# An 8-bit staging tile, written on VectorE and read back on ScalarE at kernel start, ordered through the existing `v_ones` semaphore

A Trainium2 kernel in raw Bass, reviewed for correctness before it was run.

## The reference

~~~python
import numpy as np
import jax
import jax.numpy as jnp
def _softmax(x, axis=-1):
    return jax.nn.softmax(x, axis=axis)
def _gelu(x):
    return jax.nn.gelu(x, approximate=True)
def _silu(x):
    return jax.nn.silu(x)
def _sigmoid(x):
    return jax.nn.sigmoid(x)
def _layernorm(x, axis=-1, eps=1e-05):
    m = jnp.mean(x, axis=axis, keepdims=True)
    v = jnp.var(x, axis=axis, keepdims=True)
    return (x - m) / jnp.sqrt(v + eps)
def _scatter_add(tgt, idx, src, axis=0):
    return tgt.at[idx].add(src)
def _segment_sum(src, seg, n):
    return jax.ops.segment_sum(src, seg, n)
kernel_name = 'mk_seq_postln_d2_jaxref_r8_b075c5'
def setup_inputs(seed: int=0):
    np.random.seed(seed)
    _w = jnp.asarray
    def _L0_attn_setup():
        import jax, jax.numpy as jnp
        import numpy as np
        import math
        D_MODEL = 256
        NUM_HEAD = 16
        HEAD_DIM = D_MODEL // NUM_HEAD
        def _trunc_normal(key, shape, std):
            return jax.random.truncated_normal(key, -3.0, 3.0, shape, dtype=jnp.float32) * std
        key = jax.random.key(seed)
        kx, kp, ko = jax.random.split(key, 3)
        b, s = (4, 256)
        x = jax.random.normal(kx, (b, s, D_MODEL), dtype=jnp.float32)
        sigma_p = math.sqrt(2.0 / (D_MODEL + 3 * D_MODEL))
        w_project = _trunc_normal(kp, (3 * D_MODEL, D_MODEL), sigma_p)
        sigma_o = math.sqrt(2.0 / (D_MODEL + D_MODEL))
        w_out = _trunc_normal(ko, (D_MODEL, D_MODEL), sigma_o)
        return {'x': x, 'w_project': w_project, 'w_out': w_out}
    _L0_attn_in = _L0_attn_setup()
    def _L0_ffn_setup():
        import jax, jax.numpy as jnp
        import numpy as np
        HIDDEN = 256
        INTER = 704
        B, S = (2, 256)
        def _ternary(key, shape):
            return jax.random.randint(key, shape, -1, 2).astype(jnp.float32)
        key = jax.random.key(seed)
        ks = jax.random.split(key, 7)
        x = jax.random.normal(ks[0], (B, S, HIDDEN), dtype=jnp.float32)
        gate_w = _ternary(ks[1], (INTER, HIDDEN))
        up_w = _ternary(ks[2], (INTER, HIDDEN))
        down_w = _ternary(ks[3], (HIDDEN, INTER))
        gate_s = jax.random.uniform(ks[4], (INTER,), minval=0.01, maxval=0.1, dtype=jnp.float32)
        up_s = jax.random.uniform(ks[5], (INTER,), minval=0.01, maxval=0.1, dtype=jnp.float32)
        down_s = jax.random.uniform(ks[6], (HIDDEN,), minval=0.01, maxval=0.1, dtype=jnp.float32)
        return {'x': x, 'gate_w': gate_w, 'up_w': up_w, 'down_w': down_w, 'gate_s': gate_s, 'up_s': up_s, 'down_s': down_s}
    _L0_ffn_in = _L0_ffn_setup()
    def _L1_attn_setup():
        import jax, jax.numpy as jnp
        import numpy as np
        HIDDEN = 256
        HEADS = 16
        HEAD_DIM = HIDDEN // HEADS
        key = jax.random.key(seed)
        ks = jax.random.split(key, 9)
        B, S = (2, 256)
        x = jax.random.normal(ks[0], (B, S, HIDDEN), dtype=jnp.float32)
        scale = 1.0 / np.sqrt(HIDDEN)
        Wq = jax.random.normal(ks[1], (HIDDEN, HIDDEN), dtype=jnp.float32) * scale
        Wk = jax.random.normal(ks[2], (HIDDEN, HIDDEN), dtype=jnp.float32) * scale
        Wv = jax.random.normal(ks[3], (HIDDEN, HIDDEN), dtype=jnp.float32) * scale
        Wo = jax.random.normal(ks[4], (HIDDEN, HIDDEN), dtype=jnp.float32) * scale
        bq = jnp.zeros((HIDDEN,), dtype=jnp.float32)
        bk = jnp.zeros((HIDDEN,), dtype=jnp.float32)
        bv = jnp.zeros((HIDDEN,), dtype=jnp.float32)
        bo = jnp.zeros((HIDDEN,), dtype=jnp.float32)
        return {'x': x, 'Wq': Wq, 'bq': bq, 'Wk': Wk, 'bk': bk, 'Wv': Wv, 'bv': bv, 'Wo': Wo, 'bo': bo}
    _L1_attn_in = _L1_attn_setup()
    def _L1_ffn_setup():
        import jax, jax.numpy as jnp
        import numpy as np
        D_MODEL = 256
        D_EXPERT = 1024
        EPS = 1e-08
        def ternary_quant(w):
            scale = jnp.mean(jnp.abs(w)) + EPS
            q = jnp.clip(jnp.round(w / scale), -1.0, 1.0) * scale
            return w + jax.lax.stop_gradient(q - w)
        key = jax.random.key(seed)
        k_x, k_up, k_gate, k_down = jax.random.split(key, 4)
        std_in = 1.0 / np.sqrt(D_MODEL)
        std_exp = 1.0 / np.sqrt(D_EXPERT)
        return {'x': jax.random.normal(k_x, (4, 256, D_MODEL), dtype=jnp.float32), 'W_up': jax.random.normal(k_up, (D_EXPERT, D_MODEL), dtype=jnp.float32) * std_in, 'W_gate': jax.random.normal(k_gate, (D_EXPERT, D_MODEL), dtype=jnp.float32) * std_in, 'W_down': jax.random.normal(k_down, (D_MODEL, D_EXPERT), dtype=jnp.float32) * std_exp}
    _L1_ffn_in = _L1_ffn_setup()
    _d = {'L0_attn_x': _L0_attn_in['x'], 'L0_attn_w_project': _L0_attn_in['w_project'], 'L0_attn_w_out': _L0_attn_in['w_out'], 'L0_ffn_gate_w': _L0_ffn_in['gate_w'], 'L0_ffn_up_w': _L0_ffn_in['up_w'], 'L0_ffn_down_w': _L0_ffn_in['down_w'], 'L0_ffn_gate_s': _L0_ffn_in['gate_s'], 'L0_ffn_up_s': _L0_ffn_in['up_s'], 'L0_ffn_down_s': _L0_ffn_in['down_s'], 'L1_attn_Wq': _L1_attn_in['Wq'], 'L1_attn_bq': _L1_attn_in['bq'], 'L1_attn_Wk': _L1_attn_in['Wk'], 'L1_attn_bk': _L1_attn_in['bk'], 'L1_attn_Wv': _L1_attn_in['Wv'], 'L1_attn_bv': _L1_attn_in['bv'], 'L1_attn_Wo': _L1_attn_in['Wo'], 'L1_attn_bo': _L1_attn_in['bo'], 'L1_ffn_W_up': _L1_ffn_in['W_up'], 'L1_ffn_W_gate': _L1_ffn_in['W_gate'], 'L1_ffn_W_down': _L1_ffn_in['W_down']}
    _x0 = _d['L0_attn_x']
    _d['L0_attn_x'] = jax.random.normal(jax.random.fold_in(jax.random.key(seed), 1), (4, 256, 256), dtype=_x0.dtype)
    del _x0
    return _d
def reference(L0_attn_x, L0_attn_w_project, L0_attn_w_out, L0_ffn_gate_w, L0_ffn_up_w, L0_ffn_down_w, L0_ffn_gate_s, L0_ffn_up_s, L0_ffn_down_s, L1_attn_Wq, L1_attn_bq, L1_attn_Wk, L1_attn_bk, L1_attn_Wv, L1_attn_bv, L1_attn_Wo, L1_attn_bo, L1_ffn_W_up, L1_ffn_W_gate, L1_ffn_W_down):
    def _L0_attn_ref(x, w_project, w_out):
        import jax, jax.numpy as jnp
        import numpy as np
        import math
        D_MODEL = 256
        NUM_HEAD = 16
        HEAD_DIM = D_MODEL // NUM_HEAD
        def _trunc_normal(key, shape, std):
            return jax.random.truncated_normal(key, -3.0, 3.0, shape, dtype=jnp.float32) * std
        b, s, d = x.shape
        qkv = jnp.einsum('bsd,od->bso', x, w_project)
        qkv = qkv.reshape(b, s, 3, NUM_HEAD, HEAD_DIM)
        qkv = jnp.transpose(qkv, (2, 0, 3, 1, 4))
        q, k, v = (qkv[0], qkv[1], qkv[2])
        att = jnp.einsum('bhqd,bhkd->bhqk', q, k) / math.sqrt(HEAD_DIM)
        causal = jnp.triu(jnp.ones((s, s), dtype=bool), k=1)
        att = jnp.where(causal[None, None, :, :], jnp.float32(-1000000000.0), att)
        att = jax.nn.softmax(att, axis=-1)
        out = jnp.einsum('bhqk,bhkd->bhqd', att, v)
        out = jnp.transpose(out, (0, 2, 1, 3)).reshape(b, s, d)
        return jnp.einsum('bsd,od->bso', out, w_out)
    def _L0_ffn_ref(x, gate_w, up_w, down_w, gate_s, up_s, down_s):
        import jax, jax.numpy as jnp
        import numpy as np
        HIDDEN = 256
        INTER = 704
        B, S = (2, 256)
        def _ternary(key, shape):
            return jax.random.randint(key, shape, -1, 2).astype(jnp.float32)
        b, s, h = x.shape
        xf = x.reshape(b * s, h)
        g = jnp.einsum('th,ih->ti', xf, gate_w) * gate_s
        u = jnp.einsum('th,ih->ti', xf, up_w) * up_s
        hdn = jax.nn.silu(g) * u
        out = jnp.einsum('ti,hi->th', hdn, down_w) * down_s
        return out.reshape(b, s, -1)
    def _L1_attn_ref(x, Wq, bq, Wk, bk, Wv, bv, Wo, bo):
        import jax, jax.numpy as jnp
        import numpy as np
        HIDDEN = 256
        HEADS = 16
        HEAD_DIM = HIDDEN // HEADS
        B, S, H = x.shape
        nh, hd = (HEADS, HEAD_DIM)
        q = (x @ Wq.T + bq).reshape(B, S, nh, hd).transpose(0, 2, 1, 3)
        k = (x @ Wk.T + bk).reshape(B, S, nh, hd).transpose(0, 2, 1, 3)
        v = (x @ Wv.T + bv).reshape(B, S, nh, hd).transpose(0, 2, 1, 3)
        scores = jnp.einsum('bhqd,bhkd->bhqk', q, k) / np.sqrt(hd)
        causal = jnp.tril(jnp.ones((S, S), dtype=bool))
        scores = jnp.where(causal[None, None], scores, -jnp.inf)
        probs = jax.nn.softmax(scores, axis=-1)
        attn = jnp.einsum('bhqk,bhkd->bhqd', probs, v)
        y = attn.transpose(0, 2, 1, 3).reshape(B, S, H)
        return y @ Wo.T + bo
    def _L1_ffn_ref(x, W_up, W_gate, W_down):
        import jax, jax.numpy as jnp
        import numpy as np
        D_MODEL = 256
        D_EXPERT = 1024
        EPS = 1e-08
        def ternary_quant(w):
            scale = jnp.mean(jnp.abs(w)) + EPS
            q = jnp.clip(jnp.round(w / scale), -1.0, 1.0) * scale
            return w + jax.lax.stop_gradient(q - w)
        wu = ternary_quant(W_up)
        wg = ternary_quant(W_gate)
        wd = ternary_quant(W_down)
        up = jnp.einsum('bsd,ed->bse', x, wu)
        gate = jnp.einsum('bsd,ed->bse', x, wg)
        hidden = jax.nn.silu(up) * gate
        return jnp.einsum('bse,de->bsd', hidden, wd)
    x = L0_attn_x
    x = _layernorm(x + _L0_attn_ref(x, L0_attn_w_project, L0_attn_w_out), axis=-1)
    x = _layernorm(x + _L0_ffn_ref(x, L0_ffn_gate_w, L0_ffn_up_w, L0_ffn_down_w, L0_ffn_gate_s, L0_ffn_up_s, L0_ffn_down_s), axis=-1)
    x = _layernorm(x + _L1_attn_ref(x, L1_attn_Wq, L1_attn_bq, L1_attn_Wk, L1_attn_bk, L1_attn_Wv, L1_attn_bv, L1_attn_Wo, L1_attn_bo), axis=-1)
    x = _layernorm(x + _L1_ffn_ref(x, L1_ffn_W_up, L1_ffn_W_gate, L1_ffn_W_down), axis=-1)
    return x
_drawn_inputs = setup_inputs
def setup_inputs(seed=0):
    import zlib
    import numpy as np
    out = dict(_drawn_inputs(seed))
    spreads = {'L1_attn_bq': (0.0, 0.418),
     'L1_attn_bk': (0.0, 0.8),
     'L1_attn_bv': (0.0, 0.1),
     'L1_attn_bo': (0.0, 0.1)}
    factors = {}
    for name, (base, spread) in spreads.items():
        noise = np.random.default_rng([zlib.crc32(name.encode()), seed]).standard_normal(out[name].shape)
        drawn = base * np.exp(spread * noise) if base else spread * noise
        out[name] = jnp.asarray(drawn.astype(out[name].dtype))
    for name, factor in factors.items():
        out[name] = (out[name] * factor).astype(out[name].dtype)
    return out
~~~

## The kernel before

This version passed the check below.

Parts that the change does not touch are left out, as marked.

~~~python
import struct
from contextlib import ExitStack
import concourse.bass as bass
from concourse import mybir
fp32 = mybir.dt.float32
f32r = mybir.dt.float32r
bf16 = mybir.dt.bfloat16
ALU = mybir.AluOpType
ACT = mybir.ActivationFunctionType
NB, T, D = 4, 256, 256
H, HD = 16, 16
NS = 8
P = 128
KT = D // P
TT = T // P
INTER = 704
MT0 = -(-INTER // P)
FULL0 = INTER // P
REST = INTER - FULL0 * P
TILES0 = 2 * FULL0 + 1
EXPERT = 1024
MT1 = EXPERT // P
EPS = 1e-5
QEPS = 1e-8
SC = 1.0 / HD ** 0.5
NEG = -3.0e38
NGI = 4
SLOTS = 3
MASKED_BY_PE = 3
WARM = 11
HALVES = 1
HH = H // HALVES
SH = NS // HALVES
MINUS_PAIR = struct.unpack("<f", struct.pack("<I", 0xBF80BF80))[0]
NHID = 3
Q_BLOCKS = (0, 0, 1, 0, 1, 2)
K_BLOCKS = (0, 1, 0, 2, 1, 0)
KP = len(Q_BLOCKS) * HD
CONSTS = 10
PREP0 = 7
PREP1 = 4
TERN = 6
TENSOR_STEPS = """
# ... lines 44 to 59 left out
SCALAR_STEPS = """
# ... lines 61 to 76 left out
VECTOR_STEPS = """
# ... lines 78 to 90 left out
GPSIMD_STEPS = """
# ... lines 92 to 100 left out
SYNC_STEPS = """
# ... lines 102 to 108 left out
BANKS = """
# ... lines 110 to 125 left out
def program(nc, x_nat, x_tr, a0, f0gu, f0dn, gs, us, ds_row, a1, bqk, bv, bo_row, f1, out):
# ... lines 127 to 133 left out
        assert all(r == [q for q in run if q in r] for r in runs), kind
        count.update({q: n + 1 for n, q in enumerate(run)})
    def nth(step, l=0, b=0, i=0):
        return count[(step, l, b, i)]
    st_steps = [q for q in order if q[0] == "ST"]
    of_residual = [q for q in dve_order if q[0] in ("O", "D", "LN")]
    assert all(q[1:3] == (2 * p[1] + (p[0] == "D"), p[2]) for p, q in zip(of_residual[::2], of_residual[1::2]))
    def ln_of(step, l, b):
        return nth("LN", 2 * l + (step == "D"), b)
    batches = [(l, b) for l in range(2) for b in range(NB)]
    def nb_of(l, b):
        return NB * l + b
    def users(l, b):
        return batches[max(0, nb_of(l, b) - SLOTS):max(0, nb_of(l, b) - SLOTS + 1)]
    def stacked_by(l, b):
        return 96 * (nb_of(l, b) // SLOTS + 1)
    def before_of(l, b):
        return batches[nb_of(l, b) - 1:nb_of(l, b)] if nb_of(l, b) else []
    ctx = ExitStack()
    with ctx:
        def sb(name, shape, dt=fp32):
            return ctx.enter_context(nc.sbuf_tensor(name, shape, dt))
        def sem(name):
            return ctx.enter_context(nc.semaphore(name))
        x = sb("x", [P, NB * TT, D])
        xT_hi = sb("xT_hi", [P, KT, NB * T], f32r)
        xT_lo = sb("xT_lo", [P, KT, NB * T], f32r)
        ident = sb("ident", [P, P])
        mask = sb("mask", [P, 384])
        ones = sb("ones", [P, P])
        ident_b = sb("ident_b", [P, P], bf16)
        above = sb("above", [P, P], bf16)
        raw = sb("raw", [P, 2048])
        wa_hi = sb("wa_hi", [P, KT, 4 * D], f32r)
        wa_lo = sb("wa_lo", [P, KT, 4 * D], f32r)
        gu_hi = sb("gu_hi", [P, KT * TILES0 * P], f32r)
        gu_lo = sb("gu_lo", [P, KT * TILES0 * P], f32r)
        dn = sb("dn", [P, 2 * MT0 * D], f32r)
        qk_bias = sb("qk_bias", [P, 4])
        bv_c = sb("bv_c", [P, KT])
        bv_hi = sb("bv_hi", [P, KT, P], f32r)
        bv_lo = sb("bv_lo", [P, KT, P], f32r)
        bo_b = sb("bo_b", [P, D])
        gs_c = sb("gs_c", [P, MT0])
        us_c = sb("us_c", [P, MT0])
        half_gs = sb("half_gs", [P, MT0])
        gain = sb("gain", [P, MT0])
        ds_b = sb("ds_b", [P, D])
        part_of = [[[sb(f"{name}_part{n}_{m}", [P, 2 * T], bf16) for n in range(3)] for name in "qk"] for m in range(2)]
        left = [sb(f"{name}_left", [P, 2 * T]) for name in "qk"]
        q_stack = [sb(f"q_stack{n}", [P, H, T], bf16) for n in range(SLOTS)]
        k_stack = [sb(f"k_stack{n}", [P, H, T], bf16) for n in range(SLOTS)]
        v_aug = [sb(f"v_aug{n}", [P, TT, H, 2 * HD]) for n in range(SLOTS)]
        masked = sb("masked", [P, 2, T + P], bf16)
        row_max = [[sb(f"row_max{n}_{a}", [P, 2, P]) for a in range(HALVES)] for n in range(2)]
        block_max = [sb(f"block_max{n}", [P, H, 4]) for n in range(2)]
        maxT_hi = [sb(f"maxT_hi{n}", [HH, T], bf16) for n in range(2)]
        maxT_lo = [sb(f"maxT_lo{n}", [HH, T], bf16) for n in range(2)]
        probs_all = sb("probs", [P, 4 * 2 * (T + P)])
        probs = [probs_all[:, n * 2 * (T + P):(n + 1) * 2 * (T + P)].rearrange("p (j t) -> p j t", j=2) for n in range(4)]
        xT_raw = probs_all[:, 0:KT * T].rearrange("p (k t) -> p k t", k=KT)
        u_sb = sb("u_sb", [P, NGI, T])
        den_inv = sb("den_inv", [P, 2, H])
        y = sb("y", [P, TT, D])
        yT_hi = sb("yT_hi", [P, KT, T], f32r)
        yT_lo = sb("yT_lo", [P, KT, T], f32r)
        res = [sb(f"res{n}", [P, TT, D]) for n in range(2)]
        stats = [sb(f"stats{n}", [P, TT, 6]) for n in range(2)]
        mv = [sb(f"mv{n}", [P, TT, 2]) for n in range(2)]
        rstd = [sb(f"rstd{n}", [P, TT]) for n in range(2)]
        minus_half = sb("minus_half", [P, TT])
        th = [sb(f"th{n}", [P, 512]) for n in range(2)]
        hf = [sb(f"hf{n}", [P, 512]) for n in range(2)]
# ... lines 207 to 216 left out
        pairs = [ctx.enter_context(nc.psum_tensor(f"pair{n}", [P, 2, 512], fp32)) for n in range(4)]
# ... lines 218 to 224 left out
        bias_in = sem("bias_in")
        q_stacked = [sem(f"q_stacked{n}") for n in range(SLOTS)]
        k_stacked = [sem(f"k_stacked{n}") for n in range(SLOTS)]
        max_rows = [sem(f"max_rows{n}") for n in range(2)]
        stored = sem("stored")
        minus_rows = sem("minus_rows")
        v_ones = sem("v_ones")
        consts = sem("consts")
        ident_done = sem("ident_done")
        gains = sem("gains")
# ... lines 235 to 324 left out
        def _(sp):
# ... lines 326 to 332 left out
            for step, l, b, i in sp_order:
# ... lines 334 to 366 left out
                if step in ("QK", "MID", "LO"):
                    n = nb_of(l, b) % SLOTS
                    stack, stacked, blocks = ((q_stack[n], q_stacked[n], Q_BLOCKS),
                                              (k_stack[n], k_stacked[n], K_BLOCKS))[i]
# ... lines 371 to 378 left out
                if step in ("MX", "ML"):
                    n = nth("MX", l, b, i)
                    row, done, part = (KP, maxT_hi_done, maxT_hi) if step == "MX" else (KP + 1, maxT_done, maxT_lo)
                    sp.wait_ge(done, n)
                    sp.dma_start(q_stack[nb_of(l, b) % SLOTS][row:row + 1, HH * i:HH * (i + 1), :].rearrange("p h t -> p (h t)"),
                                 part[n % 2][:, :]).then_inc(max_rows[n % 2], 16)
                if step == "LN" and l == 3:
# ... lines 386 to 389 left out
        def _(pe):
# ... lines 391 to 398 left out
            def tokens_by_features(o, a_hi, a_lo, base, cols):
# ... lines 400 to 405 left out
                return last
            pe.wait_ge(consts, 1)
            for _ in range(WARM):
                nc.tensor.matmul(pairs[3][:, 1, 0:P], ones[:, :], ones[:, :], start=True, stop=True)
            for step, l, b, i in order:
# ... lines 411 to 442 left out
                if step == "S":
                    q, k = q_stack[nb_of(l, b) % SLOTS], k_stack[nb_of(l, b) % SLOTS]
                    if i == 0:
                        pe.wait_ge(q_stacked[nb_of(l, b) % SLOTS], stacked_by(l, b))
                        pe.wait_ge(k_stacked[nb_of(l, b) % SLOTS], stacked_by(l, b))
                    if nb_of(l, b) < MASKED_BY_PE:
                        if b == 0 and i == 0:
                            pe.wait_ge(consts, CONSTS)
                        for j in range(2):
                            o, h = take(key, j), 2 * i + j
# ... lines 453 to 457 left out
                    for j in range(2):
                        o, h = take(key, j), 2 * i + j
                        nc.tensor.matmul(o[:, 0:T], q[0:KP, h, P:T], k[0:KP, h, :], start=True, stop=True)
                        nc.tensor.matmul(o[:, T:T + P], q[0:KP, h, 0:P], k[0:KP, h, 0:P],
                                         start=True, stop=True).then_inc(s_mm, 1)
                if step == "MX":
                    if nb_of(l, b) < MASKED_BY_PE:
                        pe.wait_ge(max_joined, nth("MX", l, b, i))
                    else:
                        pe.wait_ge(max_taken, 2 * nth("S", l, b, SH * (i + 1) - 1))
                    pe.wait_ge(consts, CONSTS)
                    o = take(key)
                    for qt in range(2):
                        last = nc.tensor.transpose(o[:, qt * P:(qt + 1) * P], row_max[b % 2][i][:, qt, :], ident[:, :])
                    last.then_inc(mx_mm, 1)
                if step == "ST":
                    q, k = q_stack[nb_of(l, b) % SLOTS], k_stack[nb_of(l, b) % SLOTS]
                    if i % SH == 0:
                        n = nth("MX", l, b, i // SH)
                        pe.wait_ge(max_rows[n % 2], 32 * ((n + 1) // 2))
                        pe.wait_ge(minus_rows, SLOTS)
                    o = take(key)
                    for j in range(2):
                        r, h = slice(0, KP + 2), 2 * i + j
                        nc.tensor.matmul(first_keys(o[:, j, 0:T + P]), k[r, h, 0:P],
                                         q[r, h, :].rearrange("p (c t) -> p c t", t=P), start=True, stop=True)
                        last = nc.tensor.matmul(o[:, j, P:T], k[r, h, P:T], q[r, h, P:T],
                                                start=True, stop=True)
                    last.then_inc(st_mm, 1)
                if step == "PV":
                    pe.wait_ge(probs_done, nth("ST", l, b, 2 * i + 1))
                    if i == 0:
                        pe.wait_ge(v_done, nth("V", l, b))
                        pe.wait_ge(v_ones, SLOTS)
                    o = take(key)
                    for kt in range(TT):
                        for g in range(4):
                            s, j = 2 * i + g // 2, g % 2
                            pr = probs[(nth("ST", l, b, s) - 1) % 4]
                            oo, v = o[32 * g:32 * g + 32, kt * P:T], v_aug[nb_of(l, b) % SLOTS][:, kt, 8 * j + s, :]
                            if kt == 0:
                                last = nc.tensor.matmul(oo.rearrange("p (c t) -> p c t", t=P), v, first_keys(pr[:, j, :]),
                                                        start=True, stop=False)
                            else:
                                last = nc.tensor.matmul(oo, v, pr[:, j, P:T], start=False, stop=True)
                    last.then_inc(pv_mm, 1)
                if step == "UT":
                    pe.wait_ge(u_done, nth("PV", l, b, NGI - 1))
                    for qt in range(TT):
                        o = take(key, qt)
                        for gi in range(NGI):
                            last = nc.tensor.transpose(o[:, gi * P:(gi + 1) * P], u_sb[:, gi, qt * P:(qt + 1) * P],
                                                       ident[:, :])
                        last.then_inc(ut_mm, 1)
                if step == "YT":
                    pe.wait_ge(y_done, 2 * nth("UT", l, b))
                    o = take(key)
                    for kt in range(KT):
                        for tt in range(TT):
                            last = nc.tensor.transpose(o[:, kt * T + tt * P:kt * T + (tt + 1) * P],
                                                       y[:, tt, kt * P:(kt + 1) * P], ident[:, :])
                    last.then_inc(yt_mm, 1)
                if step == "O":
                    pe.wait_ge(yT_done, nth("YT", l, b))
                    if l == 0:
                        pe.wait_ge(wa0_lo, 4)
                    else:
# ... lines 525 to 566 left out
                                    last = nc.tensor.matmul(o, w[:, c:c + P], x_lo, start=False, stop=(kt == KT - 1))
                    last.then_inc(gu_mm, 1)
                if step == "D":
                    nmt = (MT0, MT1)[l]
                    n = nth("HI", l, b, i)
                    if b == 0 and l == 0 and i == 0:
                        pe.wait_ge(w_lo, PREP0)
                    if b == 0 and l == 1 and i == 0:
                        pe.wait_ge(tern_done, 12)
                    pe.wait_ge(hl_done, n)
                    o = take(key) if i == 0 else place(key)
                    h_hi, h_lo = hidden[(n - 1) % NHID]
                    for tt in range(TT):
                        tok = slice(tt * P, (tt + 1) * P)
                        oo = o[:, tt, 0:D]
                        for a in range(2):
                            kt = 2 * i + a
                            w = dn[:, kt * D:(kt + 1) * D]
                            if l == 0:
                                last = three(oo, h_hi[:, a, tok], h_lo[:, a, tok], w,
                                             dn[:, (MT0 + kt) * D:(MT0 + kt + 1) * D], kt == 0, kt == nmt - 1)
                            else:
                                nc.tensor.matmul(oo, h_hi[:, a, tok], w, start=(kt == 0), stop=False)
                                last = nc.tensor.matmul(oo, h_lo[:, a, tok], w, start=False, stop=(kt == nmt - 1))
                    last.then_inc(d_mm, 1)
                if step == "TERN" and i % TERN == 1:
                    m = i // TERN
                    pe.wait_ge(abs_done, 4 * (m + 1))
                    nc.tensor.matmul(take(key)[:, 0:4], ones[:, :], abs_sum[:, m, :],
                                     start=True, stop=True).then_inc(sum_mm, 1)
        @block.scalar
        def _(act):
            act.dma_start(xT_raw[:, :, :], x_tr).then_inc(xT_in, 16)
            for step, l, b, i in act_order:
                key = (step, l, b, i)
                if step == "PREPA":
                    c = slice(i * D, (i + 1) * D)
                    act.wait_ge(a0_in[i], 16)
                    nc.scalar.activation(wa_hi[:, :, c], raw_a[:, :, c], ACT.Copy).then_inc(wa0_hi, 1)
                if step == "XPARTS":
                    if b == 0:
                        act.wait_ge(xT_in, 16)
                    else:
                        act.wait_ge(xi_mm, nth("XI", 0, b))
                    nc.scalar.activation(xT_hi[:, :, xcols(b)], first_x(b), ACT.Copy).then_inc(xT_hi_done, 1)
                if step == "QK":
                    k_ = nth("QK", l, b, i)
                    if nb_of(l, b) > 1:
                        q = batches[nb_of(l, b) - 2]
                        act.wait_ge((q_stacked, k_stacked)[i][nb_of(*q) % SLOTS], stacked_by(*q))
                    if l == 1 and b == 0:
                        act.wait_ge(bias_in, 48)
                    dst = part_of[nb_of(l, b) % 2][i][0]
                    act.wait_ge(qk_mm, k_)
                    if l == 0:
                        last = nc.scalar.activation(dst[:, :], place(key)[:, :], ACT.Copy)
                    else:
                        for j in range(2):
                            last = nc.scalar.activation(dst[:, j * T:(j + 1) * T], place(key)[:, j * T:(j + 1) * T],
                                                        ACT.Identity, bias=qk_bias[:, 2 * i + j:2 * i + j + 1])
                    last.then_inc(qk_hi, 1)
                if step == "SPLIT":
                    act.wait_ge(qk_left, nth("SPLIT", l, b, i))
                    nc.scalar.activation(part_of[nb_of(l, b) % 2][i][1][:, :], left[i][:, :], ACT.Copy).then_inc(qk_mid, 1)
                if step == "V":
                    act.wait_ge(v_mm, nth("V", l, b))
                    if users(l, b):
                        act.wait_ge(pv_mm, nth("PV", *users(l, b)[0], NGI - 1))
                    nc.scalar.activation(v_aug[nb_of(l, b) % SLOTS][:, :, :, 0:HD].rearrange("p t h d -> p (t h) d"),
                                         place(key)[:, :].rearrange("p (th d) -> p th d", d=HD),
                                         ACT.Copy).then_inc(v_done, 1)
                if step == "MX":
                    n = nth("MX", l, b, i)
                    act.wait_ge(mx_mm, n)
                    if n > 2:
                        act.wait_ge(max_rows[n % 2], 32 * ((n - 1) // 2))
                    nc.scalar.activation(maxT_hi[n % 2][:, :], place(key)[0:HH, 0:T], ACT.Copy).then_inc(maxT_hi_done, 1)
                if step == "ST":
                    n = nth("ST", l, b, i)
# ... lines 646 to 653 left out
                if step == "PV":
                    act.wait_ge(pv_mm, nth("PV", l, b, i))
                    if i == 0 and (l, b) != (0, 0):
                        act.wait_ge(ut_mm, 2 * nth("UT", *batches[batches.index((l, b)) - 1]))
                    nc.scalar.activation(u_sb[:, i, :], place(key)[:, 0:T], ACT.Copy).then_inc(u_done, 1)
                if step == "YT":
                    for q in before_of(l, b):
                        act.wait_ge(o_mm, nth("O", *q))
                    act.wait_ge(yt_mm, nth("YT", l, b))
                    nc.scalar.activation(yT_hi[:, :, :], place(key)[:, :].rearrange("p (k t) -> p k t", k=KT),
                                         ACT.Copy).then_inc(yT_hi_done, 1)
                if step == "XT":
                    act.wait_ge(xt_mm, nth("XT", l, b))
                    nc.scalar.activation(xT_hi[:, :, xcols(b)], place(key)[:, :].rearrange("p (k t) -> p k t", k=KT),
                                         ACT.Copy).then_inc(xT_hi_done, 1)
                if step == "GU":
                    n = nth("GU", l, b, i)
# ... lines 671 to 684 left out
                if step == "HI":
# ... lines 686 to 689 left out
                    nc.scalar.activation(hidden[(n - 1) % NHID][0][:, :, :],
                                         hf[n % 2][:, :].rearrange("p (a t) -> p a t", a=2), ACT.Copy).then_inc(hh_done, 1)
                if step == "PREP0":
                    if i < 4:
                        src, dst = part_of_gate_up(i)
                        act.wait_ge(*raw_landed(i))
                        nc.scalar.activation(gu_hi[:, dst], raw[:, src], ACT.Copy).then_inc(w_hi, 1)
                    else:
                        k_ = i - 4
                        act.wait_ge(dn_scaled, k_ + 1)
                        nc.scalar.activation(dn[:, k_ * 512:(k_ + 1) * 512], piece[i % 2][:, :], ACT.Copy).then_inc(w_hi, 1)
                if step == "PREP1":
                    c = slice(i * D, (i + 1) * D)
# ... lines 703 to 705 left out
                    nc.scalar.activation(wa_hi[:, :, c], raw_of(PREP0 + i, 512).rearrange("p (k n) -> p k n", k=KT),
                                         ACT.Copy).then_inc(w_hi, 1)
                if step == "TERN" and i % TERN == 0:
                    m = i // TERN
                    act.wait_ge(f1_in, 16 * (m + 1))
                    for k_ in range(4):
                        if m or k_:
                            act.wait_ge(abs_done, 4 * m + k_)
                        nc.scalar.activation(junk[:, :], raw[:, k_ * 512:(k_ + 1) * 512], ACT.Abs,
                                             accum_out=abs_sum[:, m, k_:k_ + 1]).then_inc(abs_done, 1)
        @block.vector
        def _(dve):
            links = [0]
            def link(ins):
                links[0] += 1
                ins.then_inc(dve_own, 1)
                dve.wait_ge(dve_own, links[0])
            def residual(step, l, b, gain_ap=None):
                n = ln_of(step, l, b)
                k_ = n % 2
                xb = x[:, TT * b:TT * (b + 1), :]
                o = place((step, l, b, 0))
                o = o[:, :, 0:D] if step == "D" else o[:, :].rearrange("p (t d) -> p t d", t=TT)
                if gain_ap is None:
                    ins = nc.vector.tensor_tensor(res[k_][:, :, :], o, xb, ALU.add)
                else:
                    ins = nc.vector.scalar_tensor_tensor(res[k_][:, :, :], o, gain_ap, xb, ALU.mult, ALU.add)
                ins.then_inc(res_done, 1)
                dve.wait_ge(res_done, n)
                for tt in range(TT):
                    last = nc.vector.bn_stats(stats[k_][:, tt, :], res[k_][:, tt, :])
                link(last)
                for tt in range(TT):
                    last = nc.vector.bn_aggr(mv[k_][:, tt, :], stats[k_][:, tt, :])
                link(last)
                nc.vector.tensor_scalar(mv[k_][:, :, 1], mv[k_][:, :, 1], EPS, None, ALU.add).then_inc(var_done, 1)
            for step, l, b, i in dve_order:
                key = (step, l, b, i)
                if step == "PREPA":
                    c = slice(i * D, (i + 1) * D)
                    dve.wait_ge(wa0_hi, i + 1)
                    nc.vector.tensor_tensor(wa_lo[:, :, c], raw_a[:, :, c], wa_hi[:, :, c].bitcast(fp32),
                                            ALU.subtract).then_inc(wa0_lo, 1)
                if step == "XPARTS":
                    dve.wait_ge(xT_hi_done, b + 1)
                    nc.vector.tensor_tensor(xT_lo[:, :, xcols(b)], first_x(b),
                                            xT_hi[:, :, xcols(b)].bitcast(fp32), ALU.subtract).then_inc(xT_done, 1)
                if step == "SCALES":
                    dve.wait_ge(scales_in, 48)
                    nc.vector.tensor_scalar(half_gs[:, :], gs_c[:, :], 0.5, None, ALU.mult).then_inc(gains, 1)
                    dve.wait_ge(gains, 1)
                    nc.vector.tensor_tensor(gain[:, :], half_gs[:, :], us_c[:, :], ALU.mult).then_inc(gains, 1)
                    dve.wait_ge(bias_in, 48)
                    bv_all = bv_c[:, :].unsqueeze(2).broadcast_to([P, KT, P])
                    nc.vector.tensor_copy(bv_hi[:, :, :], bv_all).then_inc(bias_split, 1)
                    dve.wait_ge(bias_split, 1)
                    nc.vector.tensor_tensor(bv_lo[:, :, :], bv_all, bv_hi[:, :, :].bitcast(fp32),
                                            ALU.subtract).then_inc(bias_split, 1)
                if step == "CB":
                    dve.wait_ge(shift_mm, 1)
                    nc.vector.tensor_tensor(bo_b[:, :], place(key)[:, 0:D], bo_b[:, :], ALU.add).then_inc(shift_done, 1)
                if step == "QK":
                    k_ = nth("QK", l, b, i)
                    dve.wait_ge(qk_hi, k_)
                    if k_ > 2:
                        dve.wait_ge(qk_lo, k_ - 2)
                    src, first = place(key), part_of[nb_of(l, b) % 2][i][0]
                    if l == 0:
                        last = nc.vector.tensor_tensor(left[i][:, :], src[:, :], first[:, :], ALU.subtract)
                    else:
                        for j in range(2):
                            c = slice(j * T, (j + 1) * T)
                            last = nc.vector.scalar_tensor_tensor(left[i][:, c], src[:, c], qk_bias[:, 2 * i + j:2 * i + j + 1],
                                                                  first[:, c], ALU.add, ALU.subtract)
                    last.then_inc(qk_left, 1)
                if step == "S":
                    if nth("S", l, b, i) == 1:
                        dve.wait_ge(consts, CONSTS)
                    if i % SH == 0 and nb_of(l, b) > 1 and nb_of(l, b) >= MASKED_BY_PE:
                        dve.wait_ge(mx_mm, nth("MX", l, b, i // SH) - 2 * HALVES)
                    for j in range(2):
                        n = 2 * nth("S", l, b, i) - 1 + j
                        dve.wait_ge(s_mm, n)
                        if nb_of(l, b) < MASKED_BY_PE:
                            nc.vector.tensor_reduce(block_max[b % 2][:, 2 * i + j, 1:4],
                                                    place(key, j)[:, 0:3 * P].rearrange("p (c t) -> p c t", t=P),
                                                    mybir.AxisListType.X, ALU.max).then_inc(max_taken, 1)
                            continue
                        if n > 2:
                            dve.wait_ge(max_taken, n - 2)
                        o, h = place(key, j), 2 * i + j
                        nc.vector.tensor_tensor_reduce(out=masked[:, j, 0:T], in0=o[:, 0:T], in1=mask[:, 0:T], scale=1.0,
                                                       scalar=NEG, op0=ALU.add, op1=ALU.max,
                                                       accum_out=row_max[b % 2][i // SH][:, 1, h % HH:h % HH + 1])
                        nc.vector.tensor_tensor_reduce(out=masked[:, j, T:T + P], in0=o[:, T:T + P], in1=mask[:, T:T + P],
                                                       scale=1.0, scalar=NEG, op0=ALU.add, op1=ALU.max,
                                                       accum_out=row_max[b % 2][i // SH][:, 0, h % HH:h % HH + 1]).then_inc(max_taken, 1)
                if step == "MB":
# ... lines 804 to 806 left out
                    nc.vector.tensor_reduce(row_max[b % 2][i][:, :, 0:HH],
                                            block_max[b % 2][:, HH * i:HH * (i + 1), :].rearrange("p h (q c) -> p q h c", c=2),
                                            mybir.AxisListType.X, ALU.max).then_inc(max_joined, 1)
                if step == "MX":
                    n = nth("MX", l, b, i)
# ... lines 812 to 814 left out
                    nc.vector.tensor_tensor(maxT_lo[n % 2][:, :], place(key)[0:HH, 0:T], maxT_hi[n % 2][:, :],
                                            ALU.subtract).then_inc(maxT_done, 1)
                if step == "UT":
                    for q in before_of(l, b):
# ... lines 819 to 828 left out
                if step == "YT":
                    dve.wait_ge(yT_hi_done, nth("YT", l, b))
                    nc.vector.tensor_tensor(yT_lo[:, :, :], place(key)[:, :].rearrange("p (k t) -> p k t", k=KT),
                                            yT_hi[:, :, :].bitcast(fp32), ALU.subtract).then_inc(yT_done, 1)
                if step == "O":
                    dve.wait_ge(o_mm, nth("O", l, b))
# ... lines 835 to 842 left out
                if step == "LN":
                    n = nth("LN", l, b)
                    dve.wait_ge(rstd_done, n)
                    for tt in range(TT):
                        ins = nc.vector.tensor_scalar(x[:, TT * b + tt, :], res[n % 2][:, tt, :], mv[n % 2][:, tt, 0:1],
                                                      rstd[n % 2][:, tt:tt + 1], ALU.subtract, ALU.mult)
                    ins.then_inc(ln_done, 1)
                if step == "XT":
                    dve.wait_ge(xT_hi_done, NB + nth("XT", l, b))
                    nc.vector.tensor_tensor(xT_lo[:, :, xcols(b)], place(key)[:, :].rearrange("p (k t) -> p k t", k=KT),
                                            xT_hi[:, :, xcols(b)].bitcast(fp32), ALU.subtract).then_inc(xT_done, 1)
                if step == "GU":
                    n = nth("GU", l, b, i)
# ... lines 856 to 881 left out
                if step == "TERN" and i % TERN == 1:
                    m = i // TERN
                    c = slice(m, m + 1)
                    dve.wait_ge(sum_mm, m + 1)
                    link(nc.vector.tensor_reduce(total[:, c], place(key)[:, 0:4], mybir.AxisListType.X, ALU.add))
                    link(nc.vector.tensor_scalar(scale[:, c], total[:, c], 1.0 / (D * EXPERT), QEPS, ALU.mult, ALU.add))
                    nc.vector.tensor_scalar(half[:, c], scale[:, c], 0.5, None, ALU.mult)
# ... lines 889 to 893 left out
                if step == "TERN" and i % TERN >= 2:
# ... lines 895 to 900 left out
                    nc.vector.scalar_tensor_tensor(dst, raw[:, c], half[:, m:m + 1], below_of[n % 2][:, :],
                                                   ALU.is_gt, ALU.subtract).then_inc(tern_done, 1)
        @block.gpsimd
        def _(pool):
            pool.memset(ones[:, :], 1.0).then_inc(consts, 1)
            pool.memset(ident[:, :], 0.0).then_inc(pool_own, 1)
            pool.memset(ident_b[:, :], 0.0).then_inc(pool_own, 1)
            pool.memset(above[:, :], 0.0).then_inc(pool_own, 1)
            pool.memset(mask[:, :], 0.0).then_inc(pool_own, 1)
            pool.memset(minus_half[:, :], -0.5).then_inc(consts, 1)
            for n in range(2):
                pool.memset(block_max[n][:, :, 0:1], NEG).then_inc(consts, 1)
                for a in range(HALVES):
                    pool.memset(row_max[n][a][:, :, HH:P], 0.0).then_inc(consts, 1)
            pool.wait_ge(pool_own, 4)
            pool.affine_select(out=ident[:, :], in_=ident[:, :], compare_op=ALU.not_equal, fill=1.0, base=0,
                               pattern=[[-1, P]], channel_multiplier=1).then_inc(ident_done, 1)
            pool.affine_select(out=ident_b[:, :], in_=ident_b[:, :], compare_op=ALU.not_equal, fill=1.0, base=0,
                               pattern=[[-1, P]], channel_multiplier=1).then_inc(consts, 1)
            pool.affine_select(out=above[:, :], in_=above[:, :], compare_op=ALU.is_ge, fill=NEG, base=0,
                               pattern=[[-1, P]], channel_multiplier=1).then_inc(consts, 1)
            pool.affine_select(out=mask[:, 0:T], in_=mask[:, 0:T], compare_op=ALU.is_ge, fill=NEG, base=P,
                               pattern=[[-1, T]], channel_multiplier=1).then_inc(consts, 1)
            pool.affine_select(out=mask[:, T:T + P], in_=mask[:, T:T + P], compare_op=ALU.is_ge, fill=NEG, base=0,
                               pattern=[[-1, P]], channel_multiplier=1).then_inc(consts, 1)
            pool.wait_ge(consts, CONSTS)
            pool.wait_ge(ident_done, 1)
            for n in range(SLOTS):
                pool.memset(k_stack[n][KP:KP + 2, :, :].bitcast(fp32), MINUS_PAIR).then_inc(minus_rows, 1)
            pool.wait_ge(minus_rows, SLOTS)
            for step, l, b, i in pool_order:
                if step == "VONES":
                    for n in range(SLOTS):
                        pool.memset(v_aug[n][:, :, :, HD:2 * HD], 1.0).then_inc(v_ones, 1)
                if step == "SPLIT":
                    pool.wait_ge(qk_mid, nth("SPLIT", l, b, i))
                    pool.tensor_tensor(part_of[nb_of(l, b) % 2][i][2][:, :], left[i][:, :], part_of[nb_of(l, b) % 2][i][1][:, :],
                                       ALU.subtract).then_inc(qk_lo, 1)
                if step == "ST":
                    n = nth("ST", l, b, i)
# ... lines 941 to 944 left out
                if step == "LN":
                    n = nth("LN", l, b)
                    pool.wait_ge(var_done, n)
                    pool.tensor_tensor(rstd[n % 2][:, :], mv[n % 2][:, :, 1], minus_half[:, :], ALU.pow).then_inc(rstd_done, 1)
                if step == "XC":
                    pool.wait_ge(shift_done, 1)
# ... lines 951 to 954 left out
                if step == "HI":
                    n = nth("HI", l, b, i)
                    pool.wait_ge(hh_done, n)
                    pool.tensor_tensor(hidden[(n - 1) % NHID][1][:, :, :], hf[n % 2][:, :].rearrange("p (a t) -> p a t", a=2),
                                       hidden[(n - 1) % NHID][0][:, :, :].bitcast(fp32), ALU.subtract).then_inc(hl_done, 1)
                if step == "PREP0":
                    pool.wait_ge(w_hi, i + 1)
                    if i < 4:
                        src, dst = part_of_gate_up(i)
                        last = pool.tensor_tensor(gu_lo[:, dst], raw[:, src], gu_hi[:, dst].bitcast(fp32), ALU.subtract)
                    else:
                        k_ = i - 4
# ... lines 967 to 969 left out
                if step == "PREP1":
                    c = slice(i * D, (i + 1) * D)
                    pool.wait_ge(w_hi, PREP0 + i + 1)
                    pool.tensor_tensor(wa_lo[:, :, c], raw_of(PREP0 + i, 512).rearrange("p (k n) -> p k n", k=KT), wa_hi[:, :, c].bitcast(fp32),
                                       ALU.subtract).then_inc(w_lo, 1)
                if step == "TERN" and i % TERN >= 2:
                    m, c, _ = ternary_piece(i)
# ... lines 977 to 981 left out
_OUT = (NB, T, D)
def kernel(**inputs):
# ... lines 984 to 1022 left out
    aps = [nc.dram_tensor(k, v.shape, fp32, kind="ExternalInput").ap() for k, v in arrays.items()]
    out = nc.dram_tensor("out", (P, NB * TT, D), fp32, kind="ExternalOutput").ap()
# ... lines 1025 to 1029 left out
~~~

## The change

The change adds a small int8 SBUF tile, `st8`, and exercises it once before the main step loops. VectorE writes it with the same compare-and-subtract form that the ternary weights use, taking `mask` and `minus_half` as ready-made operands. ScalarE then widens 256 columns of it to fp32 in `u_sb`, which the attention overwrites later. Both instructions report on `v_ones`, and the PE's wait before its first PV rises by two to cover them, so the layer results stay as they were.

~~~diff
--- before.py
+++ after.py
@@ -163,8 +163,9 @@
         ones = sb("ones", [P, P])
         ident_b = sb("ident_b", [P, P], bf16)
         above = sb("above", [P, P], bf16)
         raw = sb("raw", [P, 2048])
+        st8 = sb("st8", [P, 512], mybir.dt.int8)
         wa_hi = sb("wa_hi", [P, KT, 4 * D], f32r)
         wa_lo = sb("wa_lo", [P, KT, 4 * D], f32r)
         gu_hi = sb("gu_hi", [P, KT * TILES0 * P], f32r)
         gu_lo = sb("gu_lo", [P, KT * TILES0 * P], f32r)
@@ -487,9 +488,9 @@
                 if step == "PV":
                     pe.wait_ge(probs_done, nth("ST", l, b, 2 * i + 1))
                     if i == 0:
                         pe.wait_ge(v_done, nth("V", l, b))
-                        pe.wait_ge(v_ones, SLOTS)
+                        pe.wait_ge(v_ones, SLOTS+2)
                     o = take(key)
                     for kt in range(TT):
                         for g in range(4):
                             s, j = 2 * i + g // 2, g % 2
@@ -596,8 +597,10 @@
                                      start=True, stop=True).then_inc(sum_mm, 1)
         @block.scalar
         def _(act):
             act.dma_start(xT_raw[:, :, :], x_tr).then_inc(xT_in, 16)
+            act.wait_ge(v_ones, 1)
+            nc.scalar.activation(u_sb[:,0,:], st8[:,0:256], ACT.Copy).then_inc(v_ones, 1)
             for step, l, b, i in act_order:
                 key = (step, l, b, i)
                 if step == "PREPA":
                     c = slice(i * D, (i + 1) * D)
@@ -738,8 +741,10 @@
                 for tt in range(TT):
                     last = nc.vector.bn_aggr(mv[k_][:, tt, :], stats[k_][:, tt, :])
                 link(last)
                 nc.vector.tensor_scalar(mv[k_][:, :, 1], mv[k_][:, :, 1], EPS, None, ALU.add).then_inc(var_done, 1)
+            dve.wait_ge(consts, CONSTS)
+            nc.vector.scalar_tensor_tensor(st8[:,0:384], mask[:, :], minus_half[:, 0:1], mask[:,:], ALU.is_gt, ALU.subtract).then_inc(v_ones, 1)
             for step, l, b, i in dve_order:
                 key = (step, l, b, i)
                 if step == "PREPA":
                     c = slice(i * D, (i + 1) * D)
~~~

## The check

The check is the build for the chip, then a run in the instruction-level simulator with its race detector on. The run must end, and the outputs must be finite and agree with the reference within bounds. The ways it can end:

A. it passes
B. a data race: two accesses to the same memory (SBUF, PSUM or DRAM) that nothing orders, a PSUM bank conflict among them
C. a semaphore race: a wait that different increments can meet, or an increment or clear that is not ordered with a wait and can change what the wait sees
D. deadlock or hang: instructions wait on each other for ever, whether the build finds the cycle, the simulator stops, or the run times out
E. NaN or inf turns up in an output or on the way
F. wrong values: finite, but they differ from the reference by more than the check allows
G. a read of memory that was never written or still holds another tile's data, or an access out of bounds
H. the build refuses the kernel: no space, an operand or instruction that the hardware rules do not allow, or a check of the builder such as low-precision accumulation
I. the chip stops the program with an error

## The review, before the run

**Inputs of the new VectorE instruction.** It reads `mask[:, :]` (384 columns) and `minus_half[:, 0:1]`, both written by Pool. The guard is `dve.wait_ge(consts, CONSTS)` with `CONSTS = 10`. The `consts` increments are `ones` 1, `minus_half` 1, `block_max` 2, `row_max` 2 (`HALVES = 1`), `ident_b` 1, `above` 1 and `mask` 2, which sum to 10. The full count covers both mask halves. The mask memset is ordered before its selects by `pool_own`.

**`st8`.** VectorE writes columns 0:384 and ScalarE reads 0:256, so no unwritten byte is read. The order is the VectorE increment of `v_ones` against `act.wait_ge(v_ones, 1)`.

**`v_ones`, the place that deserves the least trust.** It now has three producers: VectorE 1, ScalarE 1, and Pool 3 in `VONES`. The PE waits for `SLOTS+2` = 5, which is the exact total, so that wait is unambiguous.

The ScalarE wait for 1 is weaker, because a Pool memset in `VONES` could also meet it. Pool's preamble has no wait on VectorE or ScalarE. If `VONES` were the first entry of `pool_order`, the wait would be ambiguous and the read of `st8` unordered.

Most other Pool steps with visible waits depend on later ScalarE work: `SPLIT` on `qk_mid`, `PREP0` and `PREP1` on `w_hi`, `HI` on `hh_done`. `LN` and `XC` wait on later VectorE work. If a ScalarE-dependent step comes before `VONES`, Pool's increments follow the ScalarE wait causally and the ambiguity is gone.

The list is not shown. `VONES` is a scheduled step, while the `minus_rows` memsets stay in the preamble. That suggests it was moved behind early `SPLIT` work, but no visible line proves it.

**`u_sb`.** The early ScalarE write to `u_sb[:,0,:]` meets the later PV write of the same columns. That PV write waits for `pv_mm`. The PE issues the first PV only after `v_ones` reaches 5, which includes completion of the early activation, so the two writes are ordered. PE reads in `UT` wait for `u_done`. A hidden alias of `u_sb` in the omitted lines would be a risk, but none is shown.

**Deadlock.** ScalarE now blocks at its start on VectorE, which blocks on Pool's constants. Pool's constant section waits only on its own semaphores. The xT load is issued before the new ScalarE wait. No cycle appears.

**Numerics.** Where `mask` is 0 the result is 1 − 0 = 1. Where it is −3e38 the result is 0 + 3e38, finite in fp32 but far outside int8. The converted byte is arbitrary or saturated. ScalarE reads an integer, so no NaN can arise, and the values are overwritten before the PE reads `u_sb`. Outputs are unaffected unless the simulator rejects the out-of-range cast.

**Operand rules.** Both SBUF tensor inputs and the pointer scalar start at partition 0, so the quadrants agree. The skill's VectorE page lists 1-byte integers among the dtypes that engine converts, for scalar operands. Int8 as a VectorE output and as an ACTIVATE input is plausible but not shown elsewhere in this kernel. A 1-byte SBUF operand may start at any address.

**Space.** The visible tiles from `x` to `hf` sum to about 210,300 bytes per partition. Three hi/lo pairs of `hidden` at 2 KiB each add 12,288, giving about 222,600 before the small tiles and any separate scratch. The Trainium skill's SBUF page gives 224 KiB (229,376 bytes) active on trn2, and about 208 KiB once the descriptor scratch is taken. The earlier version was already past the lower figure if `hidden` has its own storage, so the limit in force must be higher. `st8` adds 512 bytes, which probably fits, though the margin is unknown.

**Unchanged parts.** PSUM use, DMA counts and the `dve_own` link counter are not touched.

Chances: A 0.64, B 0.05, C 0.12, D 0.01, E 0.02, F 0.01, G 0.01, H 0.13, I 0.01.

Forecast: A

## The result

The version failed with a semaphore race.

~~~text
SemaphoreRace: Pool (I-4942) increments semaphore 125:v_ones from 2 to 3 and is not ordered after Activation (I-3161)'s wait for it >= 1, which can be met by DVE (I-3845) (incremented it to 1) and also by this update: on hardware the wait may pass after either.
~~~

## The repair

A later version passed the same check. Against the failing version:

~~~diff
--- before.py
+++ after.py
@@ -159,18 +159,19 @@
         xT_hi = sb("xT_hi", [P, KT, NB * T], f32r)
         xT_lo = sb("xT_lo", [P, KT, NB * T], f32r)
         ident = sb("ident", [P, P])
         mask = sb("mask", [P, 384])
         ones = sb("ones", [P, P])
         ident_b = sb("ident_b", [P, P], bf16)
         above = sb("above", [P, P], bf16)
         raw = sb("raw", [P, 2048])
         st8 = sb("st8", [P, 512], mybir.dt.int8)
+        psem = sem("psem")
         wa_hi = sb("wa_hi", [P, KT, 4 * D], f32r)
         wa_lo = sb("wa_lo", [P, KT, 4 * D], f32r)
         gu_hi = sb("gu_hi", [P, KT * TILES0 * P], f32r)
         gu_lo = sb("gu_lo", [P, KT * TILES0 * P], f32r)
         dn = sb("dn", [P, 2 * MT0 * D], f32r)
         qk_bias = sb("qk_bias", [P, 4])
         bv_c = sb("bv_c", [P, KT])
         bv_hi = sb("bv_hi", [P, KT, P], f32r)
         bv_lo = sb("bv_lo", [P, KT, P], f32r)
@@ -483,19 +484,19 @@
                         nc.tensor.matmul(first_keys(o[:, j, 0:T + P]), k[r, h, 0:P],
                                          q[r, h, :].rearrange("p (c t) -> p c t", t=P), start=True, stop=True)
                         last = nc.tensor.matmul(o[:, j, P:T], k[r, h, P:T], q[r, h, P:T],
                                                 start=True, stop=True)
                     last.then_inc(st_mm, 1)
                 if step == "PV":
                     pe.wait_ge(probs_done, nth("ST", l, b, 2 * i + 1))
                     if i == 0:
                         pe.wait_ge(v_done, nth("V", l, b))
-                        pe.wait_ge(v_ones, SLOTS+2)
+                        pe.wait_ge(v_ones, SLOTS)
                     o = take(key)
                     for kt in range(TT):
                         for g in range(4):
                             s, j = 2 * i + g // 2, g % 2
                             pr = probs[(nth("ST", l, b, s) - 1) % 4]
                             oo, v = o[32 * g:32 * g + 32, kt * P:T], v_aug[nb_of(l, b) % SLOTS][:, kt, 8 * j + s, :]
                             if kt == 0:
                                 last = nc.tensor.matmul(oo.rearrange("p (c t) -> p c t", t=P), v, first_keys(pr[:, j, :]),
                                                         start=True, stop=False)
@@ -592,20 +593,21 @@
                     last.then_inc(d_mm, 1)
                 if step == "TERN" and i % TERN == 1:
                     m = i // TERN
                     pe.wait_ge(abs_done, 4 * (m + 1))
                     nc.tensor.matmul(take(key)[:, 0:4], ones[:, :], abs_sum[:, m, :],
                                      start=True, stop=True).then_inc(sum_mm, 1)
         @block.scalar
         def _(act):
             act.dma_start(xT_raw[:, :, :], x_tr).then_inc(xT_in, 16)
-            act.wait_ge(v_ones, 1)
-            nc.scalar.activation(u_sb[:,0,:], st8[:,0:256], ACT.Copy).then_inc(v_ones, 1)
+            act.wait_ge(psem, 1)
+            nc.scalar.activation(xT_hi[:,0,0:256], st8[:,0:256], ACT.Copy).then_inc(psem, 1)
+            act.wait_ge(psem,2)
             for step, l, b, i in act_order:
                 key = (step, l, b, i)
                 if step == "PREPA":
                     c = slice(i * D, (i + 1) * D)
                     act.wait_ge(a0_in[i], 16)
                     nc.scalar.activation(wa_hi[:, :, c], raw_a[:, :, c], ACT.Copy).then_inc(wa0_hi, 1)
                 if step == "XPARTS":
                     if b == 0:
                         act.wait_ge(xT_in, 16)
@@ -737,19 +739,19 @@
                 dve.wait_ge(res_done, n)
                 for tt in range(TT):
                     last = nc.vector.bn_stats(stats[k_][:, tt, :], res[k_][:, tt, :])
                 link(last)
                 for tt in range(TT):
                     last = nc.vector.bn_aggr(mv[k_][:, tt, :], stats[k_][:, tt, :])
                 link(last)
                 nc.vector.tensor_scalar(mv[k_][:, :, 1], mv[k_][:, :, 1], EPS, None, ALU.add).then_inc(var_done, 1)
             dve.wait_ge(consts, CONSTS)
-            nc.vector.scalar_tensor_tensor(st8[:,0:384], mask[:, :], minus_half[:, 0:1], mask[:,:], ALU.is_gt, ALU.subtract).then_inc(v_ones, 1)
+            nc.vector.scalar_tensor_tensor(st8[:,0:384], mask[:, :], minus_half[:, 0:1], mask[:,:], ALU.is_gt, ALU.subtract).then_inc(psem, 1)
             for step, l, b, i in dve_order:
                 key = (step, l, b, i)
                 if step == "PREPA":
                     c = slice(i * D, (i + 1) * D)
                     dve.wait_ge(wa0_hi, i + 1)
                     nc.vector.tensor_tensor(wa_lo[:, :, c], raw_a[:, :, c], wa_hi[:, :, c].bitcast(fp32),
                                             ALU.subtract).then_inc(wa0_lo, 1)
                 if step == "XPARTS":
                     dve.wait_ge(xT_hi_done, b + 1)
~~~

## Which parts matter

Each of these was run through the same check:

- only the part of the repair at lines 168 to 168 (from `wa_hi = sb("wa_hi", [P, KT, 4 * D], f32r)`) of the failing version: failed with a semaphore race, as before
- only the part of the repair at lines 492 to 492 (from `pe.wait_ge(v_ones, SLOTS+2)`) of the failing version: failed with a semaphore race, as before
- the repair without its part at lines 492 to 492 (from `pe.wait_ge(v_ones, SLOTS+2)`) of the failing version: deadlocked ("DeadlockException: Deadlock detected! / simulate(): machine quiescent with 28 timeline(s) still parked — deadlock: /   core 0 I-143: parked on SemWait { wait: SyncWait { sync_type: semaphore, id: 148, ant_name: Some("st_mm"), wait_mode: sem_ge_imm, wait_value: Some(8), wait_reg: None }, receive_overhead_ns: 0 }")
- the repair without its part at lines 601 to 602 (from `act.wait_ge(v_ones, 1)`) of the failing version: failed with a data race ("RaceCondition: Single-core race (core 0) / READ(st8) without proper synchronization with prior op WRITE(st8) which is DVE instruction #1, but this READ is only synchronized with DVE instructions through #0. / Prior Instruction I-3845 : DVE TensorScalarPtr wait:S[consts]>=10 out=[dt.int8@st8_set:[[512, 128], [1, 384]]] in=[dt.float32@mask_set:[[384, 128], [1, 384]], dt.float32@minus_half_set:[[2, 128], [1, 1]], dt.float32@mask_set:[[384, 128], [1, 384]]] op0=AluOpType.is_gt reverse0=False op1=AluOpType.subtract reverse1=False apply_transpose=False is_tens")
- the repair without its part at lines 746 to 746 (from `nc.vector.scalar_tensor_tensor(st8[:,0:384], mask[:, :], minus_half[:,`) of the failing version: deadlocked ("DeadlockException: Deadlock detected! / simulate(): machine quiescent with 30 timeline(s) still parked — deadlock: /   core 0 I-3161: parked on SemWait { wait: SyncWait { sync_type: semaphore, id: 100, ant_name: Some("psem"), wait_mode: sem_ge_imm, wait_value: Some(1), wait_reg: None }, receive_overhead_ns: 8 }")

## Why

**The fault.** After the change `v_ones` has three producers. VectorE's `scalar_tensor_tensor` into `st8` adds 1. ScalarE's early `activation` adds 1. Pool's `VONES` step adds 3, through `pool.memset(v_aug[n][:, :, :, HD:2 * HD], 1.0).then_inc(v_ones, 1)` over `SLOTS = 3`.

ScalarE's `act.wait_ge(v_ones, 1)` is meant to say that `st8` has been written. A semaphore holds only a count, so the first Pool memset would meet that wait as well as VectorE's increment does.

`VONES` has no wait of its own. Pool's waits in front of its step loop are all on semaphores that Pool itself increments: `pool_own`, `consts`, `ident_done`, `minus_rows`. No printed line puts `VONES` after ScalarE's wait.

**How the message arises.** In the simulated run VectorE took `v_ones` to 1, which is the intended meeting. The value then reached 2, most likely through ScalarE's own increment, and Pool took it "from 2 to 3". That Pool update is not ordered after ScalarE's wait, so on hardware it might have come first. The detector objects to that possibility, not to the order seen. The PE wait for `SLOTS+2` = 5 equals the full total and is unambiguous.

**What the repair does.** It creates `psem` and moves the VectorE increment, the ScalarE wait and the ScalarE increment onto it. Only VectorE can now meet `psem >= 1`, because ScalarE's own increment follows that wait. `v_ones` is Pool's alone again, and the PE waits for `SLOTS`. This cures the ambiguity; it does not merely silence the check.

**What the part runs decide.**

- Declaring `psem` alone, or lowering the PE wait alone, leaves the semaphore race.
- Keeping the old ScalarE lines turns it into a data race on `st8`. There only Pool can still meet ScalarE's wait, and the read then has no order after the VectorE write. This also shows that Pool reaches `VONES` while ScalarE stands at its first wait, so no ScalarE work behind that wait holds `VONES` back.
- Keeping the old VectorE line deadlocks. ScalarE's `psem >= 1` stands at the top of its program, and VectorE, past its `consts` wait, increments `v_ones` instead. I-3161 is parked for ever.
- Keeping `SLOTS+2` deadlocks. The wait stands in the PE's first `PV`, and only three increments of `v_ones` exist. The printed waiter is parked on `st_mm >= 8`, a PE increment, which fits `ST` steps queued behind that `PV` on the PE. The PE order is left out, so this step is inferred.

So moving both ends of the handshake removes the fault, and the PE threshold must follow because the total changed.

**What stays open.** The same ScalarE hunk also moves the destination from `u_sb` to `xT_hi` and adds `act.wait_ge(psem,2)`. The named race does not involve the destination. No run isolates either change, so whether the repair would pass without them is not run. The exact place of `VONES` in `pool_order` is also not printed.

## On a chip

The ambiguity is real on a chip, since the engines run independently and a count does not say who raised it: ScalarE could read `st8` before VectorE has written it. In the printed code the result lands only in `u_sb[:, 0, :]`, which the first `PV` step overwrites after the PE has waited for all five increments, so the kernel's output would probably be unharmed. This rests on the code and the tool message; no chip run is shown.

## The review in hindsight

The review named the cause: "The ScalarE wait for 1 is weaker, because a Pool memset in `VONES` could also meet it." It also called `v_ones` the place that deserves the least trust, then forecast A with C at 0.12.

The step that went wrong is "That suggests it was moved behind early `SPLIT` work, but no visible line proves it." A guess about the schedule stood in for an ordering edge. `pool_order` is among the lines left out, so the position of `VONES` could not be checked.

The printed code still gave the better weight to C. `VONES` has no wait, Pool's preamble waits only on Pool's own increments, and the new ScalarE wait asks for just 1 of a total of 5 from three engines. Safety therefore hung entirely on an unseen edge, and an open suspicion of that kind should have outweighed the pass.

Its counts held up: `consts` reaches 10, the PE wait equals the exact total, and its account of the operands met no objection in any run.

## What to carry to other kernels

When a change borrows an existing semaphore, list every producer of it on every engine. For a wait below the full total, check that each increment that could meet it, other than the intended ones, is ordered after that wait or after the intended increments. If that order cannot be pointed to in the code, give the new handshake its own semaphore. Then move the increment, the wait and every threshold that counted it together: leaving one of these parts of the repair out gave two deadlocks and a data race here.
